# A change to a kernel

A Trainium2 kernel in Tile for eight cores. Each change is traced through the code before it is run; then its result is given, and at the end why.

## The inputs

From the reference program:

~~~python
kernel_name = 'mk_perceiver_d1_seqx_r8_f3d151'
~~~

The reference program's inputs, by name, type and shape, before any split over the cores:

~~~text
x: bfloat16 [32, 32, 256]
ctx_512: bfloat16 [32, 257, 64]
L0_xattn_Wq: bfloat16 [2048, 256]
L0_xattn_w_kc_q: bfloat16 [16, 128, 192]
L0_xattn_w_kc_kv: bfloat16 [16, 128, 64]
L0_xattn_W_qr: bfloat16 [16, 192, 64]
L0_xattn_W_kr: bfloat16 [16, 64, 64]
L0_xattn_Wo: bfloat16 [256, 2048]
L0_attn_wq_codes: bfloat16 [256, 2048]
L0_attn_wq_scales: bfloat16 [8, 2048]
L0_attn_bq: bfloat16 [2048]
L0_attn_wk_codes: bfloat16 [256, 2048]
L0_attn_wk_scales: bfloat16 [8, 2048]
L0_attn_bk: bfloat16 [2048]
L0_attn_wv_codes: bfloat16 [256, 2048]
L0_attn_wv_scales: bfloat16 [8, 2048]
L0_attn_bv: bfloat16 [2048]
L0_attn_wo_codes: bfloat16 [2048, 256]
L0_attn_wo_scales: bfloat16 [64, 256]
L0_attn_bo: bfloat16 [256]
L0_ffn_router_weight: bfloat16 [64, 256]
L0_ffn_gate_up_proj: bfloat16 [64, 256, 192]
L0_ffn_down_proj: bfloat16 [64, 96, 256]
~~~

## The kernel

This version passes the check below.

~~~python
import numpy as np
import concourse.bass as bass
from concourse import mybir
from concourse.kernels.custom_comms.mesh import tile_mesh_allgather_device
from concourse.masks import make_identity
BF = mybir.dt.bfloat16
F16 = mybir.dt.float16
F32 = mybir.dt.float32
ACT = mybir.ActivationFunctionType
OP = mybir.AluOpType
AX = mybir.AxisListType
ALL = ("core_a", "core_b", "hbm")
GROUPS = [list(range(8))]
def input_shard_spec():
    return {
        "x": (ALL, None, None),
        "ctx_512": (ALL, None, None),
        "L0_xattn_Wq": (ALL, None),
        "L0_xattn_w_kc_q": (ALL, None, None),
        "L0_xattn_w_kc_kv": (ALL, None, None),
        "L0_xattn_W_qr": (ALL, None, None),
        "L0_xattn_W_kr": (ALL, None, None),
        "L0_xattn_Wo": (None, ALL),
        "L0_attn_wq_codes": (None, ALL),
        "L0_attn_wq_scales": (None, ALL),
        "L0_attn_wk_codes": (None, ALL),
        "L0_attn_wk_scales": (None, ALL),
        "L0_attn_wv_codes": (None, ALL),
        "L0_attn_wv_scales": (None, ALL),
        "L0_attn_wo_codes": (ALL, None),
        "L0_attn_wo_scales": (ALL, None),
    }
def _dram(ap, offset, dims):
    base = ap[tuple(slice(None) for _ in ap.shape)]
    return bass.AP(base.tensor, offset, dims)
def _rope():
    dim, n = 64, 257
    inv = 1.0 / 10000.0 ** (np.arange(0, dim, 2, dtype=np.float32) / dim)
    fr = np.arange(n, dtype=np.float32)[:, None] * inv[None, :]
    sin = np.repeat(np.sin(fr), 2, axis=-1)
    cos = np.repeat(np.cos(fr), 2, axis=-1)
    sin[:, :32] *= -1.0
    return np.concatenate([cos, sin], axis=1).astype(np.float32)
def kernel(tc, ins, outs):
    nc = tc.nc
    out = outs[0]
    rope_d = nc.inline_tensor(_rope(), name="rope_tab")
    pre = np.zeros((8, 8), np.float32)
    for p in range(8):
        pre[p, :p] = 1.0 / 128.0
    pre_d = nc.inline_tensor(pre, name="pre_tab")
    E = mybir.EngineType
    with (
        tc.sbuf_pool(name="const", bufs=1) as cp,
        tc.sbuf_pool(name="wk", bufs=2) as wk,
        tc.psum_pool(name="ps", bufs=3) as ps,
        tc.manual_schedule(engines={E.PE, E.Activation, E.DVE}),
    ):
        turn = [0]
        def bank(k=None, dt=F32):
            if k is None:
                k = turn[0] % 7
                turn[0] += 1
            return ps.tile([128, 512 if dt == F32 else 1024], dt, name="bank", tag=f"bank{k}", bufs=1)
        accb = ps.tile([128, 512], F32, name="accb", tag="acc", bufs=1)
        def spin(n, bk=None):
            dst = accb[:, 256:512] if bk is None else bank(bk)[:, 0:256]
            for _ in range(n):
                nc.tensor.matmul(dst, lhsT=zz[:, 0:128], rhs=zz[:], start=True, stop=True)
        def spin_into(n, into):
            for _ in range(n):
                nc.tensor.matmul(into, lhsT=zz[:, 0:128], rhs=zz[:], start=False, stop=False)
        def split(hi, lo, src):
            nc.scalar.copy(out=hi, in_=src)
            nc.vector.tensor_tensor(out=lo, in0=src, in1=hi, op=OP.subtract)
        def gather(dst, src, stream):
            tile_mesh_allgather_device(tc, dst, src, "R p f -> S p R f", replica_groups=GROUPS, stream=stream)
        def load(dst, src):
            return nc.sync.dma_start(out=dst, in_=src)
        pid = nc.sync.partition_id()
        bz = cp.tile([128, 2304], BF, name="bz")
        zz = cp.tile([128, 256], BF, name="zz")
        nc.vector.memset(zz[:], 0.0)
        spin(10)
        nc.vector.memset(bz[:], 0.0)
        x_sb = cp.tile([128, 256], BF, name="x_sb")
        wq = cp.tile([128, 2, 256], BF, name="wq")
        wkq = cp.tile([128, 2, 192], BF, name="wkq")
        wkr = cp.tile([64, 2, 64], BF, name="wkr")
        wqr = cp.tile([96, 2, 2, 64], BF, name="wqr")
        nc.scalar.dma_start(out=wkq[:], in_=ins["L0_xattn_w_kc_q"][:, :, :].rearrange("h k q -> k h q"))
        nc.scalar.dma_start(out=x_sb[:], in_=ins["x"][:, :, :].flatten().rearrange("(p f) -> p f", p=128))
        half = cp.tile([128, 1], F32, name="half")
        nc.vector.memset(half[:], -0.5)
        dummy = cp.tile([128, 1], F32, name="dummy")
        nc.scalar.activation(out=dummy[:], in_=half[:], func=ACT.Exp)
        load(wqr[:], ins["L0_xattn_W_qr"][:, :, :].rearrange("h (c q) r -> q h c r", c=2))
        load(wkr[:], ins["L0_xattn_W_kr"][:, :, :].rearrange("h d r -> d h r"))
        load(wq[:], ins["L0_xattn_Wq"][:, :].rearrange("(h k) d -> k h d", h=2))
        ctx = ins["ctx_512"]
        kv = cp.tile([128, 4, 2, 64], BF, name="kv")
        for c in range(2):
            load(kv[:, :, c, :], ctx[:, 128 * c:128 * c + 128, :].rearrange("b p d -> p b d"))
        tab = cp.tile([128, 2, 128], F32, name="tab")
        load(tab[:], rope_d[0:256, :].rearrange("(c p) f -> p c f", c=2))
        wkv = cp.tile([128, 2, 64], BF, name="wkv")
        nc.scalar.dma_start(out=wkv[:], in_=ins["L0_xattn_w_kc_kv"][:, :, :].rearrange("h k d -> k h d"))
        wo = cp.tile([128, 2, 256], BF, name="wo")
        nc.scalar.dma_start(out=wo[:], in_=ins["L0_xattn_Wo"][:, :].rearrange("(c o) k -> o c k", c=2))
        kvx = cp.tile([128, 4, 64], BF, name="kvx")
        load(kvx[:], _dram(ctx, 256 * 64, [[0, 128], [257 * 64, 4], [1, 64]]))
        tabx = cp.tile([128, 128], F32, name="tabx")
        load(tabx[:], _dram(rope_d, 256 * 128, [[0, 128], [1, 128]]))
        cod = cp.tile([128, 4, 2, 256], BF, name="cod", tag="s9")
        scales = {}
        for i, n in enumerate("qkv"):
            load(cod[:, i], ins[f"L0_attn_w{n}_codes"][:, :].rearrange("(p c) f -> p c f", c=2))
            scales[n] = cp.tile([128, 256], BF, name=f"scales_{n}")
            load(scales[n][:], _dram(ins[f"L0_attn_w{n}_scales"], 0, [[256, 8], [0, 16], [1, 256]]))
        load(cod[:, 3], ins["L0_attn_wo_codes"][:, :].rearrange("(h k) f -> k h f", h=2))
        scales["o"] = cp.tile([128, 2, 256], BF, name="scales_o")
        for h in range(2):
            load(scales["o"][:, h, :], _dram(ins["L0_attn_wo_scales"], h * 4 * 256, [[256, 4], [0, 32], [1, 256]]))
        load(bz[0:1, 0:2048], ins["L0_attn_bq"][:].unsqueeze(0))
        load(bz[0:1, 2048:2304], ins["L0_attn_bo"][:].unsqueeze(0))
        bv = cp.tile([16, 128], BF, name="bv")
        load(bv[:], ins["L0_attn_bv"][:].rearrange("(h k) -> h k", h=16))
        rw = cp.tile([64, 256], BF, name="rw")
        load(rw[:], ins["L0_ffn_router_weight"][:, :])
        prem = cp.tile([128, 8], F32, name="prem")
        load(prem[:], pre_d[bass.ds(pid, 1), :].to_broadcast([128, 8]))
        idf = cp.tile([128, 128], F32, name="idf")
        make_identity(nc, idf[:])
        ones = cp.tile([128, 128], BF, name="ones")
        nc.vector.memset(ones[:], 1.0)
        e0 = cp.tile([128, 128], BF, name="e0")
        nc.vector.memset(e0[:], 0.0)
        nc.vector.memset(e0[0:1, :], 1.0)
        idb = cp.tile([128, 128], BF, name="idb")
        nc.vector.tensor_copy(out=idb[:], in_=idf[:])
        def norm_s(xin):
            st = wk.tile([128, 6], F32, name="bnst", tag="bnst")
            nc.vector.bn_stats(out=st[:], in_=xin)
            mv = wk.tile([128, 2], F32, name="bnmv", tag="bnmv")
            nc.vector.bn_aggr(out=mv[:], in_=st[:])
            rs = wk.tile([128, 1], F32, name="rstd", tag="rstd")
            nc.vector.tensor_scalar(out=mv[:, 1:2], in0=mv[:, 1:2], scalar1=1e-5, scalar2=None, op0=OP.add)
            op = nc.gpsimd.tensor_tensor(out=rs[:], in0=mv[:, 1:2], in1=half[:], op=OP.pow)
            return mv, rs, op
        def norm_x(xin, mv, rs):
            xn = wk.tile([128, 256], F32, name="xn", tag="xn", bufs=1)
            nc.vector.tensor_scalar(out=xn[:], in0=xin, scalar1=mv[:, 0:1], scalar2=rs[:], op0=OP.subtract, op1=OP.mult)
            return xn
        def norm_a(xin):
            mv, rs, _ = norm_s(xin)
            return norm_x(xin, mv, rs)
        def norm_b(xn, name, dt=BF, bk=5):
            pt = bank(bk)
            for c in range(2):
                nc.tensor.transpose(pt[:, 128 * c:128 * c + 128], xn[:, c:256:2], idf[:])
            hi = cp.tile([128, 2, 128], dt, name=name + "_hi")
            lo = cp.tile([128, 2, 128], BF, name=name + "_lo")
            split(hi[:].rearrange("p c t -> p (c t)"), lo[:].rearrange("p c t -> p (c t)"), pt[:, :256])
            return hi, lo
        mv1, rs1, pow1 = norm_s(x_sb[:])
        kdx = cp.tile([128, 4, 2, 64], F32, name="kdx", tag="s10")
        kcx = cp.tile([128, 4, 64], F32, name="kcx", tag="r1")
        rtx = cp.tile([128, 4, 64], F32, name="rtx", tag="r2")
        with tc.issue_after(pow1.ins):
            nc.gpsimd.tensor_tensor(out=kcx[:], in0=kvx[:], in1=tabx[:, 0:64].unsqueeze(1).to_broadcast([128, 4, 64]), op=OP.mult)
            for a, b in ((0, 32), (32, 0)):
                nc.gpsimd.tensor_tensor(out=rtx[:, :, a:a + 32], in0=kvx[:, :, b:b + 32], in1=tabx[:, 64 + a:96 + a].unsqueeze(1).to_broadcast([128, 4, 32]), op=OP.mult)
        kc = cp.tile([128, 4, 2, 64], F32, name="kc", tag="s7")
        rt = cp.tile([128, 4, 2, 64], F32, name="rt", tag="s8")
        kd = cp.tile([128, 4, 2, 2, 64], F32, name="kd", tag="s0")
        flat2 = lambda t: t.rearrange("p a b -> p (a b)")
        wrt = cp.tile([64, 512], BF, name="wrt")
        pk = bank(dt=BF)
        for h in range(2):
            for c in range(2):
                o = 96 * (2 * h + c)
                nc.tensor.transpose(pk[0:64, o:o + 96], wqr[:, h, c, :], idb[0:96, 0:96])
        for h in range(2):
            nc.tensor.transpose(pk[0:64, 384 + 64 * h:448 + 64 * h], wkr[:, h, :], idb[0:64, 0:64])
        nc.vector.tensor_copy(out=wrt[:], in_=pk[0:64, 0:512])
        xn1 = norm_x(x_sb[:], mv1, rs1)
        wkqt = cp.tile([96, 4, 128], BF, name="wkqt")
        pq_ = bank(dt=BF)
        for h in range(2):
            for c in range(2):
                o = 128 * (2 * h + c)
                nc.tensor.transpose(pq_[0:96, o:o + 128], wkq[:, h, 96 * c:96 * c + 96], idb[:])
        t1 = cp.tile([96, 2, 4, 64], BF, name="t1")
        p1 = bank()
        for h in range(2):
            for c in range(2):
                o = 64 * (2 * h + c)
                nc.tensor.matmul(p1[0:96, o:o + 64], lhsT=wrt[:, 96 * (2 * h + c):96 * (2 * h + c) + 96], rhs=wrt[:, 384 + 64 * h:448 + 64 * h], start=True, stop=True)
        nc.vector.tensor_copy(out=flat2(wkqt[:]), in_=pq_[0:96, 0:512])
        split(flat2(t1[:, 0]), flat2(t1[:, 1]), p1[0:96, 0:256])
        t2 = cp.tile([128, 2, 2, 64], BF, name="t2")
        p2_ = bank()
        for h in range(2):
            for k, (l, c) in enumerate(((0, 0), (0, 1), (1, 0), (1, 1))):
                nc.tensor.matmul(p2_[:, 64 * h:64 * h + 64], lhsT=wkqt[:, 2 * h + c, :], rhs=t1[:, l, 2 * h + c, :], start=(k == 0), stop=(k == 3))
        x1h, x1l = norm_b(xn1, "xa")
        nc.vector.tensor_tensor(out=kc[:], in0=kv[:], in1=tab[:, :, 0:64].unsqueeze(1).to_broadcast([128, 4, 2, 64]), op=OP.mult)
        split(flat2(t2[:, 0]), flat2(t2[:, 1]), p2_[:, 0:128])
        a_mine = cp.tile([128, 2, 2, 128], BF, name="a_mine")
        pa = bank()
        for c in range(2):
            for h in range(2):
                o = 128 * c + 64 * h
                for l in range(2):
                    nc.tensor.matmul(pa[:, o:o + 64], lhsT=wq[:, h, c:256:2], rhs=t2[:, l, h, :], start=(l == 0), stop=(l == 1))
        for a, b in ((0, 32), (32, 0)):
            nc.vector.tensor_tensor(out=rt[:, :, :, a:a + 32], in0=kv[:, :, :, b:b + 32], in1=tab[:, :, 64 + a:96 + a].unsqueeze(1).to_broadcast([128, 4, 2, 32]), op=OP.mult)
        split(flat2(a_mine[:, 0]), flat2(a_mine[:, 1]), pa[:, 0:256])
        def rope_add(b):
            nc.vector.tensor_tensor(out=kd[:, b], in0=kc[:, b].unsqueeze(2).to_broadcast([128, 2, 2, 64]), in1=rt[:, b].unsqueeze(2).to_broadcast([128, 2, 2, 64]), op=OP.add)
        wot = cp.tile([128, 2, 256], BF, name="wot")
        pw = bank(dt=BF)
        for h in range(2):
            for c in range(2):
                nc.tensor.transpose(pw[:, 256 * h + 128 * c:256 * h + 128 * c + 128], wo[:, c, 128 * h:128 * h + 128], idb[:])
        a_all = cp.tile([128, 8, 2, 2, 128], BF, name="a_all", tag="s3")
        gather(a_all[:].rearrange("p r l c m -> p r (l c m)"), a_mine[:].rearrange("p l c m -> p (l c m)"), "a")
        nc.scalar.copy(out=wot[:].rearrange("p h d -> p (h d)"), in_=pw[:, 0:512])
        for b in range(4):
            rope_add(b)
        kt_hi = cp.tile([128, 4, 258], BF, name="kt_hi")
        kt_lo = cp.tile([128, 4, 258], BF, name="kt_lo")
        ktp = []
        for bb in range(2):
            ktp.append(bank())
            for i in range(4):
                b, c = 2 * bb + i // 2, i % 2
                nc.tensor.transpose(ktp[bb][:, 128 * i:128 * i + 128], kd[:, b, c].rearrange("p r d -> p (r d)"), idf[:])
        b_mine = cp.tile([128, 2, 256], BF, name="b_mine")
        pb = bank()
        for h in range(2):
            nc.tensor.matmul(pb[64 * h:64 * h + 64, 0:256], lhsT=wkv[:, h, :], rhs=wot[:, h, :], start=True, stop=True)
        split(b_mine[:, 0], b_mine[:, 1], pb[:, 0:256])
        b_all = cp.tile([128, 8, 2, 256], BF, name="b_all", tag="s4")
        gather(b_all[:].rearrange("p r l m -> p r (l m)"), b_mine[:].rearrange("p l m -> p (l m)"), "b")
        trig = [i for i in nc.cur_bb.bb.instructions if "Trigger" in type(i).__name__][-1]
        w_mine = cp.tile([128, 4, 512], F16, name="w_mine", tag="s2")
        def dequant(i):
            n = "qkvo"[i]
            sc = scales[n][:] if n == "o" else scales[n][:].unsqueeze(1).to_broadcast([128, 2, 256])
            nc.vector.tensor_tensor(out=w_mine[:, i].rearrange("p (c f) -> p c f", c=2), in0=cod[:, i], in1=sc, op=OP.mult)
        nc.vector.tensor_tensor(out=kdx[:], in0=kcx[:].unsqueeze(2).to_broadcast([128, 4, 2, 64]), in1=rtx[:].unsqueeze(2).to_broadcast([128, 4, 2, 64]), op=OP.add)
        for bb in range(2):
            split(kt_hi[:, 2 * bb:2 * bb + 2, 0:256], kt_lo[:, 2 * bb:2 * bb + 2, 0:256], ktp[bb][:].rearrange("p (b k) -> p b k", b=2))
        px = bank()
        for b in range(4):
            nc.tensor.transpose(px[:, 2 * b:2 * b + 2], kdx[0:2, b].rearrange("p r d -> p (r d)"), idf[0:2, 0:2])
        split(kt_hi[:, :, 256:258], kt_lo[:, :, 256:258], px[:, 0:8].rearrange("p (b k) -> p b k", b=4))
        for i in range(4):
            dequant(i)
        spin(8)
        w_all = cp.tile([128, 8, 4, 2, 256], F16, name="w_all")
        gather(w_all[:].rearrange("p r l c m -> p r (l c m)"), w_mine[:].rearrange("p l m -> p (l m)"), "w")
        tri = cp.tile([128, 128], BF, name="tri")
        selm = cp.tile([128, 64, 32], BF, name="selm")
        selt = cp.tile([128, 8, 128], BF, name="selt")
        kv2 = cp.tile([128, 4, 2, 129], F16, name="kv2", tag="s9")
        kdx1 = cp.tile([128, 4, 65], F32, name="kdx1")
        with tc.issue_after(trig):
            nc.gpsimd.tensor_copy(out=kv2[:, :, :, 0:64], in_=kd[:, :, :, 0, :])
            nc.gpsimd.tensor_tensor(out=kv2[:, :, :, 65:129], in0=kd[:, :, :, 0, :], in1=kv2[:, :, :, 0:64], op=OP.subtract)
            nc.gpsimd.memset(kv2[:, :, :, 64:65], 1.0)
            nc.gpsimd.memset(kdx1[:, :, 64:65], 1.0)
            nc.gpsimd.tensor_copy(out=kdx1[:, :, 0:64], in_=kdx[:, :, 0, :])
            nc.gpsimd.memset(tri[:], 1.0)
            nc.gpsimd.affine_select(out=tri[:], in_=tri[:], compare_op=OP.is_gt, fill=0.0, base=0, pattern=[[1, 128]], channel_multiplier=-1)
            nc.gpsimd.tensor_copy(out=selm[:], in_=idb[:, 0:64].unsqueeze(2).to_broadcast([128, 64, 32]))
            nc.gpsimd.tensor_copy(out=selt[:], in_=prem[:].unsqueeze(2).to_broadcast([128, 8, 128]))
        qs = [cp.tile([128, 4, 8, 32], BF, name=f"qs{i}", tag=("s7", "s8")[i]) for i in range(2)]
        last = {}
        halves = [(slice(64 * s, 64 * s + 64), slice(64 - 64 * s, 128 - 64 * s)) for s in range(2)]
        pqs = {}
        def qa_mm(ph):
            for jj in range(2):
                pq = accb[:, 256 * jj:256 * jj + 256] if ph else bank(4 + jj)[:, 0:256]
                for j in range(2):
                    r = 4 * ph + 2 * jj + j
                    k = 0
                    for c in range(2):
                        for l, xx in ((0, x1h), (0, x1l), (1, x1h)):
                            last["qa"] = nc.tensor.matmul(pq[:, 128 * j:128 * j + 128], lhsT=a_all[:, r, l, c, :], rhs=xx[:, c, :], start=(k == 0), stop=(k == 5))
                            k += 1
                if ph == 0:
                    pqs[0, jj] = pq.rearrange("p (r b t) -> p b r t", r=2, b=4), slice(2 * jj, 2 * jj + 2)
            if ph == 1:
                pqs[1, 0] = accb[:].rearrange("p (r b t) -> p b r t", r=4, b=4), slice(4, 8)
        def qa_hi(ph):
            for jj in range(2 - ph):
                pqv, rs = pqs[ph, jj]
                for s, (hi, lo) in enumerate(halves):
                    nc.scalar.copy(out=qs[s][hi, :, rs, :], in_=pqv[hi])
        def qa_lo(ph):
            for s, (hi, lo) in enumerate(halves):
                for jj in range(2 - ph):
                    pqv, rs = pqs[ph, jj]
                    nc.vector.tensor_tensor(out=qs[s][lo, :, rs, :], in0=pqv[hi], in1=qs[s][hi, :, rs, :], op=OP.subtract)
        ct_hi = cp.tile([128, 8, 128], BF, name="ct_hi", tag="s5")
        ct_lo = cp.tile([128, 8, 128], BF, name="ct_lo", tag="s6")
        csb = cp.tile([128, 2, 4, 2, 64], F32, name="csb", tag="s1")
        st = [dict() for _ in range(8)]
        def s_mm(i):
            ph, b = divmod(i, 4)
            st[i]["sp"] = sp = [bank(2 * (i % 2) + s) for s in range(2)]
            for s in range(2):
                for k, kt in enumerate((kt_hi, kt_lo)):
                    nc.tensor.matmul(sp[s][:, 0:257], lhsT=qs[s][:, b, 4 * ph:4 * ph + 4, :].rearrange("p r t -> p (r t)"), rhs=kt[:, b, 0:257], start=(k == 0), stop=(k == 1))
        def s_max(i, mid=None):
            sp = st[i]["sp"]
            st[i]["nm"] = nm = wk.tile([128, 2], F32, name="nm", tag="nm", bufs=3)
            for s in range(2):
                nc.vector.tensor_reduce(out=nm[:, s:s + 1], in_=sp[s][:, 0:257], axis=AX.X, op=OP.max, negate=True)
                if s == 0 and mid is not None:
                    c_mul(mid)
        def s_exp(i, s):
            b, sp, nm = i % 4, st[i]["sp"], st[i]["nm"]
            if s == 0:
                st[i]["pp"] = wk.tile([128, 2, 258], F32, name="pp", tag="pp", bufs=3)
            pp = st[i]["pp"]
            nc.scalar.activation(out=pp[:, s, 0:257], in_=sp[s][:, 0:257], func=ACT.Exp, bias=nm[:, s:s + 1])
            if s == 1:
                st[i]["pr"] = pr = wk.tile([128, 2, 65], F32, name="pr", tag="pr", bufs=3)
                nc.gpsimd.tensor_tensor(out=pr[:], in0=kdx1[:, b:b + 1, :].to_broadcast([128, 2, 65]), in1=pp[:, :, 256:257].to_broadcast([128, 2, 65]), op=OP.mult)
        def t_mm(i):
            pp = st[i]["pp"]
            st[i]["tp"] = tp = bank(4 + i % 2)
            for s in range(2):
                for c in range(2):
                    nc.tensor.transpose(tp[:, 256 * s + 128 * c:256 * s + 128 * c + 128], pp[:, s, 128 * c:128 * c + 128], idf[:])
        def t_hi(i):
            st[i]["pth"] = pth = wk.tile([128, 4, 128], F16, name="pth", tag="pth", bufs=2)
            nc.scalar.copy(out=pth[:].rearrange("p c t -> p (c t)"), in_=st[i]["tp"][:, 0:512])
        def t_lo(i):
            st[i]["ptl"] = ptl = wk.tile([128, 4, 128], BF, name="ptl", tag="ptl", bufs=2)
            fl = lambda t: t[:].rearrange("p c t -> p (c t)")
            nc.vector.tensor_tensor(out=fl(ptl), in0=st[i]["tp"][:], in1=fl(st[i]["pth"]), op=OP.subtract)
        def pv_mm(i):
            b, pt = i % 4, (st[i]["pth"], st[i]["ptl"])
            st[i]["pc"] = pc = bank(6)
            for s in range(2):
                for k, (a, c, l) in enumerate(((0, 0, 0), (0, 0, 1), (0, 1, 1), (0, 1, 0), (1, 0, 0), (1, 1, 0))):
                    nc.tensor.matmul(pc[:, 65 * s:65 * s + 65 - l], lhsT=pt[a][:, 2 * s + c, :], rhs=kv2[:, b, c, 65 * l:65 + 64 * l], start=(k == 0), stop=(k == 5))
        def c_out(i):
            ph, b = divmod(i, 4)
            pcv = st[i]["pc"][:, 0:130].rearrange("p (s d) -> p s d", s=2)
            st[i]["cs"] = cs = wk.tile([128, 2, 65], F32, name="cs", tag="cs", bufs=3)
            nc.vector.tensor_tensor(out=cs[:], in0=pcv, in1=st[i]["pr"][:], op=OP.add)
        def c_mul(i):
            ph, b = divmod(i, 4)
            cs = st[i]["cs"]
            eng = nc.vector if i == 7 else nc.gpsimd
            rin = wk.tile([128, 2], F32, name="rin", tag="rin", bufs=3)
            nc.vector.reciprocal(out=rin[:], in_=cs[:, :, 64])
            eng.tensor_tensor(out=csb[:, ph, b], in0=cs[:, :, 0:64], in1=rin[:].unsqueeze(2).to_broadcast([128, 2, 64]), op=OP.mult)
        def ctr_mm(ph):
            st[ph]["pct"] = pct = bank(ph)
            for b in range(4):
                if ph == 1 and b == 3:
                    spin_into(3, po)
                nc.tensor.transpose(pct[:, 128 * b:128 * b + 128], csb[:, ph, b].rearrange("p s d -> p (s d)"), idf[:])
        def ctr_split(ph):
            dst = lambda t: t[:, 4 * ph:4 * ph + 4, :].rearrange("p l (b t) -> p b l t", b=4)
            split(dst(ct_hi), dst(ct_lo), st[ph]["pct"][:].rearrange("p (b l t) -> p b l t", b=4, l=4))
        po = accb[:, 0:256]
        def bo_mm(ph):
            if ph == 0:
                nc.tensor.matmul(po, lhsT=idb[:], rhs=x_sb[:], start=True, stop=False)
            mms = [(cc, r, l) for cc, l in ((ct_hi, 0), (ct_hi, 1), (ct_lo, 0)) for r in range(4 * ph, 4 * ph + 4)]
            for k, (cc, r, l) in enumerate(mms):
                nc.tensor.matmul(po, lhsT=cc[:, r, :], rhs=b_all[:, r, l, :], start=False, stop=(ph == 1 and k == 11))
        gu = cp.tile([128, 2, 2, 64, 96], BF, name="gu")
        wd = cp.tile([128, 16, 3, 256], BF, name="wd")
        gud = ins["L0_ffn_gate_up_proj"][:, :, :].rearrange("e (p c) (i f) -> c i p e f", c=2, i=2)
        dnd = ins["L0_ffn_down_proj"][:, :, :].rearrange("e i o -> (e i) o").rearrange("(g p j) o -> p g j o", p=128, j=3)
        qa_mm(0)
        qa_hi(0)
        qa_lo(0)
        qa_mm(1)
        s_mm(0)
        qa_hi(1)
        s_max(0)
        s_exp(0, 0)
        s_exp(0, 1)
        s_mm(1)
        s_max(1)
        qa_lo(1)
        prev = []
        for g in range(4):
            ld = [load(gu[:, c, i, 16 * g:16 * g + 16], gud[c, i, :, 16 * g:16 * g + 16]) for c in range(2) for i in range(2)]
            ld.append(load(wd[:, 4 * g:4 * g + 4], dnd[:, 4 * g:4 * g + 4]))
            for l in ld:
                src = last["qa"] if len(prev) < 2 else prev[-2]
                tc.add_manual_dep(l.ins, src.ins.name, mybir.DependencyInfo(mybir.DependencyClass.Sync, mybir.DependencyReason.DATA), reason="order")
                prev.append(l)
        for i in range(8):
            t_mm(i)
            if i < 6:
                s_mm(i + 2)
            if i >= 1:
                if i < 7:
                    s_max(i + 1, i - 3 if i >= 3 else None)
                t_lo(i - 1)
                pv_mm(i - 1)
                if i < 7:
                    s_exp(i + 1, 0)
                t_hi(i)
                if i < 7:
                    s_exp(i + 1, 1)
            else:
                s_exp(1, 0)
                t_hi(0)
                s_exp(1, 1)
            if i >= 2:
                c_out(i - 2)
            if i == 7:
                c_mul(4)
                c_mul(5)
                ctr_mm(0)
        t_lo(7)
        pv_mm(7)
        c_out(6)
        ctr_split(0)
        c_out(7)
        c_mul(6)
        c_mul(7)
        bo_mm(0)
        ctr_mm(1)
        spin_into(3, po)
        ctr_split(1)
        bo_mm(1)
        xr1 = cp.tile([128, 256], F32, name="xr1", tag="r1")
        mv2, rs2, _ = norm_s(po)
        nc.scalar.copy(out=xr1[:], in_=po)
        bvt = cp.tile([128, 16], BF, name="bvt")
        pbv = bank(dt=BF)
        nc.tensor.transpose(pbv[:, 0:16], bv[:], idb[0:16, 0:16])
        nc.scalar.copy(out=bvt[:], in_=pbv[:, 0:16])
        rwt = cp.tile([128, 2, 64], BF, name="rwt")
        pr = bank(dt=BF)
        for c in range(2):
            nc.tensor.transpose(pr[:, 64 * c:64 * c + 64], rw[:, c:256:2], idb[0:64, 0:64])
        nc.scalar.copy(out=rwt[:].rearrange("p c e -> p (c e)"), in_=pr[:, 0:128])
        def bvo(h0, h1):
            if h0 == 0:
                nc.tensor.matmul(po, lhsT=e0[:], rhs=bz[:, 2048:2304], start=True, stop=False)
            for h in range(h0, h1):
                nc.tensor.matmul(po, lhsT=bvt[:, h:h + 1].to_broadcast([128, 128]), rhs=w_all[:, h // 2, 3, h % 2, :], start=False, stop=False)
        spin(5, 0)
        bvo(0, 6)
        xn2 = norm_x(xr1[:], mv2, rs2)
        x2h, x2l = norm_b(xn2, "xb", F16)
        bvo(6, 9)
        xrs = cp.tile([128, 2, 256], BF, name="xrs")
        nc.gpsimd.tensor_copy(out=xrs[:, 0], in_=xr1[:])
        nc.gpsimd.tensor_tensor(out=xrs[:, 1], in0=xr1[:], in1=xrs[:, 0], op=OP.subtract)
        qh = [cp.tile([128, 16, 128], BF, name=f"qh{i}", tag=("s0", "s1")[i]) for i in range(2)]
        kh = [cp.tile([128, 16, 128], BF, name=f"kh{i}", tag=("s2", "s9")[i]) for i in range(2)]
        pqk = {}
        part = lambda t, q: t[:, 4 * q:4 * q + 4]
        def qk(q, wi, bk):
            pqk[q, wi] = pq = bank(bk)
            terms = [[(w_all[:, h // 2, wi, c, 128 * (h % 2):128 * (h % 2) + 128], xx[:, c, :]) for xx in (x2h, x2l) for c in range(2)] for h in range(4 * q, 4 * q + 4)]
            if wi == 0:
                for j in range(4):
                    terms[j].insert(0, (bz[:, 128 * (4 * q + j):128 * (4 * q + j) + 128], e0[:]))
            n = len(terms[0])
            order = [(j, i) for j in range(4) for i in range(n)]
            if (q, wi) == (0, 0):
                order = [(j, i) for i0, i1 in ((0, 1), (1, 3), (3, 5)) for j in range(4) for i in range(i0, i1)]
            for k, (j, i) in enumerate(order):
                l, rr = terms[j][i]
                nc.tensor.matmul(pq[:, 128 * j:128 * j + 128], lhsT=l, rhs=rr, start=(k == 0), stop=(k == len(order) - 1))
            nc.scalar.copy(out=part((qh, kh)[wi][0], q).rearrange("p h t -> p (h t)"), in_=pq[:])
        def qk_lo(q, wi):
            dst = (qh, kh)[wi]
            fl = lambda t: part(t, q).rearrange("p h t -> p (h t)")
            nc.vector.tensor_tensor(out=fl(dst[1]), in0=pqk[q, wi][:], in1=fl(dst[0]), op=OP.subtract)
        sst = {}
        nm2 = cp.tile([128, 16], F32, name="nm2")
        sm2 = cp.tile([128, 16], F32, name="sm2")
        p2 = cp.tile([128, 16, 32], F32, name="p2", tag="s7")
        p2u = cp.tile([128, 16, 32], F32, name="p2u", tag="s8")
        p2hl = cp.tile([128, 2, 16, 32], BF, name="p2hl", tag="s10")
        p2h, p2l = p2hl[:, 0], p2hl[:, 1]
        bc = lambda t, q: part(t, q).unsqueeze(2).to_broadcast([128, 4, 32])
        def scores(q, bk):
            sst[q] = bank(bk)
            for h in range(4):
                for i, (a, b_) in enumerate(((0, 0), (1, 0), (0, 1))):
                    for b in range(4):
                        nc.tensor.matmul(sst[q][32 * b:32 * b + 32, 32 * h:32 * h + 32], lhsT=qh[a][:, 4 * q + h, 32 * b:32 * b + 32], rhs=kh[b_][:, 4 * q + h, 32 * b:32 * b + 32], start=(i == 0), stop=(i == 2), tile_position=(0, 32 * b))
        sv = lambda q: sst[q][:, 0:128].rearrange("p (h k) -> p h k", h=4)
        def sm_a(q):
            sm_a1(q)
            sm_a2(q)
        def sm_a1(q):
            s3 = sv(q)
            nc.vector.tensor_reduce(out=part(nm2, q), in_=s3, axis=AX.X, op=OP.max)
        def sm_a2(q):
            nc.vector.tensor_tensor(out=part(p2, q), in0=sv(q), in1=bc(nm2, q), op=OP.subtract)
        def sm_e(q):
            nc.scalar.activation(out=part(p2, q), in_=part(p2, q), func=ACT.Exp, scale=float(128.0 ** -0.5))
        def sm_b(q):
            sm_b1(q)
            sm_b2(q)
            sm_b3(q)
        def sm_b1(q):
            nc.vector.tensor_reduce(out=part(sm2, q), in_=part(p2, q), axis=AX.X, op=OP.add)
            nc.vector.reciprocal(out=part(sm2, q), in_=part(sm2, q))
        def sm_b2(q):
            nc.vector.tensor_tensor(out=part(p2, q), in0=part(p2, q), in1=bc(sm2, q), op=OP.mult)
        def sm_b3(q):
            nc.vector.transpose(out=part(p2u, q).rearrange("p h q -> p (h q)"), in_=part(p2, q).rearrange("p h q -> p (h q)"))
        def sm_d(q):
            nc.scalar.copy(out=part(p2h, q), in_=part(p2u, q))
            nc.gpsimd.tensor_tensor(out=part(p2l, q), in0=part(p2u, q), in1=part(p2h, q), op=OP.subtract)
        vt = cp.tile([128, 2, 2048], BF, name="vt", tag="s3")
        vh, vl = vt[:, 0], vt[:, 1]
        pvb = {}
        def vproj(vv, bk):
            pvb[vv] = pvv = bank(bk)
            for j in range(2):
                for k, (xx, c) in enumerate(((x2h, 0), (x2h, 1), (x2l, 0), (x2l, 1))):
                    nc.tensor.matmul(pvv[:, 256 * j:256 * j + 256], lhsT=xx[:, c, :], rhs=w_all[:, 2 * vv + j, 2, c, :], start=(k == 0), stop=(k == 3))
            nc.scalar.copy(out=vh[:, 512 * vv:512 * vv + 512], in_=pvv[:])
        def v_lo(vv):
            sl = slice(512 * vv, 512 * vv + 512)
            nc.vector.tensor_tensor(out=vl[:, sl], in0=pvb[vv][:], in1=vh[:, sl], op=OP.subtract)
        ot = cp.tile([128, 2, 16, 128], BF, name="ot", tag="s4")
        oh, ol = ot[:, 0], ot[:, 1]
        pob = {}
        def pv2(h0, h1, bks, base=None):
            if bks:
                pob[h0] = [bank(k) for k in bks]
            base = h0 if base is None else base
            for h in range(h0, h1):
                for i, (v, p) in enumerate(((vh, p2h), (vl, p2h), (vh, p2l))):
                    for b in range(4):
                        nc.tensor.matmul(pob[base][b][:, 32 * (h - base):32 * (h - base) + 32], lhsT=v[32 * b:32 * b + 32, 128 * h:128 * h + 128], rhs=p[32 * b:32 * b + 32, h, :], start=(i == 0), stop=(i == 2), tile_position=(32 * b, 0))
        def o_hi(h0, h1, b):
            nc.scalar.copy(out=oh[:, h0:h1, 32 * b:32 * b + 32], in_=pob[h0][b][:, 0:32 * (h1 - h0)].rearrange("p (h q) -> p h q", q=32))
        def o_lo(h0, h1, b):
            sl = lambda t: t[:, h0:h1, 32 * b:32 * b + 32]
            nc.vector.tensor_tensor(out=sl(ol), in0=pob[h0][b][:, 0:32 * (h1 - h0)].rearrange("p (h q) -> p h q", q=32), in1=sl(oh), op=OP.subtract)
        def oproj(h0, h1, lo):
            o = (oh, ol)[lo]
            for h in range(h0, h1):
                nc.tensor.matmul(po, lhsT=o[:, h, :], rhs=w_all[:, h // 2, 3, h % 2, :], start=False, stop=(h == 15 and lo == 1))
        qk(0, 0, 0)
        qk_lo(0, 0)
        qk(0, 1, 1)
        qk_lo(0, 1)
        qk(1, 0, 2)
        qk_lo(1, 0)
        scores(0, 5)
        sm_a(0)
        qk(1, 1, 3)
        qk_lo(1, 1)
        sm_e(0)
        sm_b(0)
        qk(2, 0, 0)
        qk_lo(2, 0)
        scores(1, 6)
        sm_a(1)
        qk(2, 1, 1)
        qk_lo(2, 1)
        sm_e(1)
        sm_d(0)
        sm_b(1)
        qk(3, 0, 2)
        qk_lo(3, 0)
        scores(2, 5)
        sm_a(2)
        qk(3, 1, 3)
        qk_lo(3, 1)
        sm_e(2)
        vproj(0, 4)
        sm_d(1)
        sm_b1(2)
        v_lo(0)
        bvo(9, 12)
        scores(3, 6)
        sm_a1(3)
        sm_b2(2)
        sm_a2(3)
        sm_b3(2)
        sm_e(3)
        vproj(1, 0)
        sm_d(2)
        sm_b1(3)
        v_lo(1)
        sm_b2(3)
        sm_b3(3)
        pv2(0, 4, (5, 3, 2, 1))
        vproj(2, 4)
        pv2(4, 8, None, 0)
        for b in range(4):
            o_hi(0, 8, b)
            o_lo(0, 8, b)
            if b == 1:
                v_lo(2)
        sm_d(3)
        vproj(3, 0)
        v_lo(3)
        for i in range(2):
            nc.tensor.matmul(po, lhsT=idb[:], rhs=xrs[:, i], start=False, stop=False)
        oproj(0, 8, 0)
        bvo(12, 16)
        pv2(8, 12, (6, 4, 5, 3))
        for b in range(4):
            o_hi(8, 12, b)
            o_lo(8, 12, b)
        oproj(0, 8, 1)
        pv2(12, 16, (2, 1, 0, 6))
        for b in range(4):
            o_hi(12, 16, b)
            o_lo(12, 16, b)
        oproj(8, 12, 0)
        oproj(8, 12, 1)
        oproj(12, 16, 0)
        oproj(12, 16, 1)
        nc.scalar.activation(out=dummy[:], in_=half[:], func=ACT.Silu)
        xr2 = cp.tile([128, 256], F32, name="xr2", tag="r2")
        mv3, rs3, _ = norm_s(po)
        nc.scalar.copy(out=xr2[:], in_=po)
        xn3 = norm_x(xr2[:], mv3, rs3)
        spin(9, 0)
        x3h, x3l = norm_b(xn3, "xc")
        hub = [cp.tile([128, 10, 384], BF, name="hub0", tag="s3"), cp.tile([128, 6, 384], BF, name="hub1", tag="s4")]
        hu = lambda g: hub[g // 10][:, g % 10, :]
        def gate_up(g):
            gate_mm(g)
            hu_mul(g)
        pus = {}
        def gate_mm(g):
            pg, pu_ = bank(2 * (g % 3)), bank(2 * (g % 3) + 1)
            for i in range(2):
                for j in range(3):
                    for c in range(2):
                        nc.tensor.matmul((pg, pu_)[i][:, 128 * j:128 * j + 128], lhsT=gu[:, c, i, 4 * g:4 * g + 4, :].rearrange("p e f -> p (e f)")[:, j:384:3], rhs=x3h[:, c, :], start=(c == 0), stop=(c == 1))
            pus[g] = pu_, (sg := wk.tile([128, 384], BF, name="sg", tag="sg", bufs=3))
            nc.scalar.activation(out=sg[:], in_=pg[:, 0:384], func=ACT.Silu)
        def hu_mul(g):
            nc.vector.tensor_tensor(out=hu(g), in0=pus[g][0][:, 0:384], in1=pus[g][1][:], op=OP.mult)
        gate_mm(0)
        pl = bank(6)
        for i in range(4):
            nc.tensor.matmul(pl[:, 0:64], lhsT=(x3h, x3l)[i // 2][:, i % 2, :], rhs=rwt[:, i % 2, :], start=(i == 0), stop=(i == 3))
        lg = cp.tile([128, 64], F32, name="lg")
        nc.vector.tensor_copy(out=lg[:], in_=pl[:, 0:64])
        m8 = cp.tile([128, 8], F32, name="m8")
        nc.vector.max(out=m8[:], in_=lg[:])
        mask = cp.tile([128, 64], BF, name="mask")
        nc.vector.tensor_scalar(out=mask[:], in0=lg[:], scalar1=m8[:, 7:8], scalar2=None, op0=OP.is_ge)
        nm8 = cp.tile([128, 1], F32, name="nm8")
        nc.vector.tensor_scalar(out=nm8[:], in0=m8[:, 0:1], scalar1=-0.5, scalar2=None, op0=OP.mult)
        hu_mul(0)
        gate_up(1)
        th = cp.tile([128, 64], F32, name="th")
        nc.scalar.activation(out=th[:], in_=lg[:], func=ACT.Tanh, bias=nm8[:], scale=0.5)
        ex = cp.tile([128, 64], F32, name="ex")
        nc.vector.tensor_scalar(out=ex[:], in0=th[:], scalar1=-1.0, scalar2=1.0, op0=OP.mult, op1=OP.add)
        nc.vector.reciprocal(out=ex[:], in_=ex[:])
        nc.vector.scalar_tensor_tensor(out=ex[:], in0=th[:], scalar=1.0, in1=ex[:], op0=OP.add, op1=OP.mult)
        gate_up(2)
        pcn = bank(6)
        nc.tensor.matmul(pcn[:, 0:64], lhsT=ones[:], rhs=mask[:], start=True, stop=True)
        cnt = cp.tile([128, 64], BF, name="cnt")
        nc.vector.tensor_copy(out=cnt[:], in_=pcn[:, 0:64])
        cnt_all = cp.tile([128, 8, 64], BF, name="cnt_all")
        gather(cnt_all[:], cnt[:], "c")
        wm = cp.tile([128, 64], F32, name="wm")
        wsum = cp.tile([128, 1], F32, name="wsum")
        nc.vector.scalar_tensor_tensor(out=wm[:], in0=ex[:], scalar=1.0, in1=mask[:], op0=OP.mult, op1=OP.mult, accum_out=wsum[:])
        nc.vector.reciprocal(out=wsum[:], in_=wsum[:])
        nc.vector.tensor_scalar(out=wm[:], in0=wm[:], scalar1=wsum[:], scalar2=None, op0=OP.mult)
        NPRE = 10
        for g in range(3, NPRE):
            gate_up(g)
        pcs = bank(6)
        nc.tensor.matmul(pcs[:, 0:64], lhsT=tri[:], rhs=mask[:], start=True, stop=False)
        for r in range(8):
            nc.tensor.matmul(pcs[:, 0:64], lhsT=selt[:, r, :], rhs=cnt_all[:, r, :], start=False, stop=(r == 7))
        wf = cp.tile([128, 2, 64], BF, name="wf")
        for i in range(2):
            nc.vector.scalar_tensor_tensor(out=wf[:, i], in0=pcs[:, 0:64], scalar=127.5, in1=wm[:], op0=OP.is_lt, op1=OP.mult)
        gate_up(NPRE)
        pwt = bank(6, dt=BF)
        nc.tensor.transpose(pwt[:, 0:128], wf[:].rearrange("p i e -> p (i e)"), idb[:])
        wt = cp.tile([128, 128], BF, name="wt")
        nc.vector.tensor_copy(out=wt[:], in_=pwt[:, 0:128])
        wbc = cp.tile([128, 16, 128], BF, name="wbc", tag="s1")
        py = accb[:, 0:128]
        def wsel(q):
            pbc = bank(6)
            for j in range(4):
                g = 4 * q + j
                nc.tensor.matmul(pbc[:, 128 * j:128 * j + 128], lhsT=selm[:, 4 * g:4 * g + 4, :].rearrange("p e m -> p (e m)"), rhs=wt[:], start=True, stop=True)
            nc.scalar.copy(out=wbc[:, 4 * q:4 * q + 4].rearrange("p g t -> p (g t)"), in_=pbc[:])
        def hmul(g):
            h3 = hu(g).rearrange("p (j t) -> p j t", j=3)
            nc.vector.tensor_tensor(out=h3, in0=h3, in1=wbc[:, g:g + 1, :].to_broadcast([128, 3, 128]), op=OP.mult)
        def down(g, dst, c):
            for j in range(3):
                nc.tensor.matmul(dst, lhsT=hu(g)[:, 128 * j:128 * j + 128], rhs=wd[:, g, j, 128 * c:128 * c + 128], start=(g == 0 and j == 0), stop=(g == 15 and j == 2))
        nh = nd = 0
        for k, g in enumerate(range(NPRE + 1, 16)):
            gate_up(g)
            if k < 4:
                wsel(k)
            for _ in range(3):
                if nh < min(4 * (k + 1), 16):
                    hmul(nh)
                    nh += 1
            while k > 0 and nd < nh - 3:
                down(nd, py, 0)
                nd += 1
        while nh < 16:
            hmul(nh)
            nh += 1
        y_mine = cp.tile([128, 2, 128], BF, name="y_mine")
        y_all = cp.tile([128, 8, 2, 128], BF, name="y_all", tag="s0")
        od = out[:, :, :].rearrange("(r b) s d -> (b s) r d", r=8)
        py1 = bank(2)[:, 0:128]
        n1 = 0
        while nd < 16:
            if n1 < 3:
                down(n1, py1, 1)
                n1 += 1
            down(nd, py, 0)
            nd += 1
        for g in range(n1, 16):
            down(g, py1, 1)
        for c, p in enumerate((py, py1)):
            nc.vector.tensor_tensor(out=y_mine[:, c], in0=p, in1=xr2[:, 128 * c:128 * c + 128], op=OP.add)
            gather(y_all[:, :, c, :], y_mine[:, c], f"y{c}")
        nc.sync.dma_start(out=od, in_=y_all[:].rearrange("p r c d -> p r (c d)"))
~~~

## The check

Each version is built for the chip and then run in the instruction-level simulator with its race detector on. The run must end, and the outputs must be finite and agree with the reference within bounds. A version can fail by a data race, a semaphore race, a deadlock, NaN or inf, wrong values, a read of memory that it has not written, or a refusal by the build. The simulator fills memory that was never written with NaN and refuses most reads of bytes that still belong to an earlier tile. Tile gives a tile its slot at its first write; tiles of one tag take their slots in the order in which the code first writes them, while other ready work may be reordered; a deadlock over slots is found when the kernel is built. The race detector takes semaphore waits and drains, with what follows from them, as order. Queue order serves between TensorE's matmuls and transposes, except in the row-tile case below; on another engine it does not order a compute instruction's write after an earlier compute instruction's read, whatever the distance. It also counts as data races, when nothing orders them, two engines on one PSUM bank and 32-partition quadrant, reads included; two matmuls from different row tiles of one tiling mode into one bank and quadrant; and two Pool instructions in which different Q7 cores both read or both write the same 16 partitions, the cores being counted from each operand's start partition. A wait on an engine's compute instruction covers its earlier compute instructions. Most reads of SBUF or PSUM bytes last written under another tensor's name are refused, padding included.

## Change 1, to the kernel above

~~~diff
--- before.py
+++ after.py
@@ -78,11 +78,9 @@
         def load(dst, src):
             return nc.sync.dma_start(out=dst, in_=src)
         pid = nc.sync.partition_id()
-        bz = cp.tile([128, 2304], BF, name="bz")
         zz = cp.tile([128, 256], BF, name="zz")
         nc.vector.memset(zz[:], 0.0)
         spin(10)
-        nc.vector.memset(bz[:], 0.0)
         x_sb = cp.tile([128, 256], BF, name="x_sb")
         wq = cp.tile([128, 2, 256], BF, name="wq")
         wkq = cp.tile([128, 2, 192], BF, name="wkq")
@@ -121,6 +119,8 @@
         scales["o"] = cp.tile([128, 2, 256], BF, name="scales_o")
         for h in range(2):
             load(scales["o"][:, h, :], _dram(ins["L0_attn_wo_scales"], h * 4 * 256, [[256, 4], [0, 32], [1, 256]]))
+        bz = cp.tile([128, 2304], BF, name="bz")
+        nc.gpsimd.memset(bz[:], 0.0)
         load(bz[0:1, 0:2048], ins["L0_attn_bq"][:].unsqueeze(0))
         load(bz[0:1, 2048:2304], ins["L0_attn_bo"][:].unsqueeze(0))
         bv = cp.tile([16, 128], BF, name="bv")
@@ -162,18 +162,15 @@
             lo = cp.tile([128, 2, 128], BF, name=name + "_lo")
             split(hi[:].rearrange("p c t -> p (c t)"), lo[:].rearrange("p c t -> p (c t)"), pt[:, :256])
             return hi, lo
-        mv1, rs1, pow1 = norm_s(x_sb[:])
         kdx = cp.tile([128, 4, 2, 64], F32, name="kdx", tag="s10")
         kcx = cp.tile([128, 4, 64], F32, name="kcx", tag="r1")
         rtx = cp.tile([128, 4, 64], F32, name="rtx", tag="r2")
-        with tc.issue_after(pow1.ins):
-            nc.gpsimd.tensor_tensor(out=kcx[:], in0=kvx[:], in1=tabx[:, 0:64].unsqueeze(1).to_broadcast([128, 4, 64]), op=OP.mult)
-            for a, b in ((0, 32), (32, 0)):
-                nc.gpsimd.tensor_tensor(out=rtx[:, :, a:a + 32], in0=kvx[:, :, b:b + 32], in1=tabx[:, 64 + a:96 + a].unsqueeze(1).to_broadcast([128, 4, 32]), op=OP.mult)
         kc = cp.tile([128, 4, 2, 64], F32, name="kc", tag="s7")
         rt = cp.tile([128, 4, 2, 64], F32, name="rt", tag="s8")
         kd = cp.tile([128, 4, 2, 2, 64], F32, name="kd", tag="s0")
         flat2 = lambda t: t.rearrange("p a b -> p (a b)")
+        def rope_add(b):
+            nc.vector.tensor_tensor(out=kd[:, b], in0=kc[:, b].unsqueeze(2).to_broadcast([128, 2, 2, 64]), in1=rt[:, b].unsqueeze(2).to_broadcast([128, 2, 2, 64]), op=OP.add)
         wrt = cp.tile([64, 512], BF, name="wrt")
         pk = bank(dt=BF)
         for h in range(2):
@@ -183,29 +180,33 @@
         for h in range(2):
             nc.tensor.transpose(pk[0:64, 384 + 64 * h:448 + 64 * h], wkr[:, h, :], idb[0:64, 0:64])
         nc.vector.tensor_copy(out=wrt[:], in_=pk[0:64, 0:512])
-        xn1 = norm_x(x_sb[:], mv1, rs1)
         wkqt = cp.tile([96, 4, 128], BF, name="wkqt")
         pq_ = bank(dt=BF)
         for h in range(2):
             for c in range(2):
                 o = 128 * (2 * h + c)
                 nc.tensor.transpose(pq_[0:96, o:o + 128], wkq[:, h, 96 * c:96 * c + 96], idb[:])
+        nc.scalar.copy(out=flat2(wkqt[:]), in_=pq_[0:96, 0:512])
+        mv1, rs1, pow1 = norm_s(x_sb[:])
+        with tc.issue_after(pow1.ins):
+            nc.gpsimd.tensor_tensor(out=kcx[:], in0=kvx[:], in1=tabx[:, 0:64].unsqueeze(1).to_broadcast([128, 4, 64]), op=OP.mult)
+            for a, b in ((0, 32), (32, 0)):
+                nc.gpsimd.tensor_tensor(out=rtx[:, :, a:a + 32], in0=kvx[:, :, b:b + 32], in1=tabx[:, 64 + a:96 + a].unsqueeze(1).to_broadcast([128, 4, 32]), op=OP.mult)
         t1 = cp.tile([96, 2, 4, 64], BF, name="t1")
         p1 = bank()
         for h in range(2):
             for c in range(2):
                 o = 64 * (2 * h + c)
                 nc.tensor.matmul(p1[0:96, o:o + 64], lhsT=wrt[:, 96 * (2 * h + c):96 * (2 * h + c) + 96], rhs=wrt[:, 384 + 64 * h:448 + 64 * h], start=True, stop=True)
-        nc.vector.tensor_copy(out=flat2(wkqt[:]), in_=pq_[0:96, 0:512])
         split(flat2(t1[:, 0]), flat2(t1[:, 1]), p1[0:96, 0:256])
         t2 = cp.tile([128, 2, 2, 64], BF, name="t2")
         p2_ = bank()
         for h in range(2):
             for k, (l, c) in enumerate(((0, 0), (0, 1), (1, 0), (1, 1))):
                 nc.tensor.matmul(p2_[:, 64 * h:64 * h + 64], lhsT=wkqt[:, 2 * h + c, :], rhs=t1[:, l, 2 * h + c, :], start=(k == 0), stop=(k == 3))
-        x1h, x1l = norm_b(xn1, "xa")
+        xn1 = norm_x(x_sb[:], mv1, rs1)
+        split(flat2(t2[:, 0]), flat2(t2[:, 1]), p2_[:, 0:128])
         nc.vector.tensor_tensor(out=kc[:], in0=kv[:], in1=tab[:, :, 0:64].unsqueeze(1).to_broadcast([128, 4, 2, 64]), op=OP.mult)
-        split(flat2(t2[:, 0]), flat2(t2[:, 1]), p2_[:, 0:128])
         a_mine = cp.tile([128, 2, 2, 128], BF, name="a_mine")
         pa = bank()
         for c in range(2):
@@ -213,29 +214,30 @@
                 o = 128 * c + 64 * h
                 for l in range(2):
                     nc.tensor.matmul(pa[:, o:o + 64], lhsT=wq[:, h, c:256:2], rhs=t2[:, l, h, :], start=(l == 0), stop=(l == 1))
-        for a, b in ((0, 32), (32, 0)):
-            nc.vector.tensor_tensor(out=rt[:, :, :, a:a + 32], in0=kv[:, :, :, b:b + 32], in1=tab[:, :, 64 + a:96 + a].unsqueeze(1).to_broadcast([128, 4, 2, 32]), op=OP.mult)
+        a, b = 0, 32
+        nc.vector.tensor_tensor(out=rt[:, :, :, a:a + 32], in0=kv[:, :, :, b:b + 32], in1=tab[:, :, 64 + a:96 + a].unsqueeze(1).to_broadcast([128, 4, 2, 32]), op=OP.mult)
         split(flat2(a_mine[:, 0]), flat2(a_mine[:, 1]), pa[:, 0:256])
-        def rope_add(b):
-            nc.vector.tensor_tensor(out=kd[:, b], in0=kc[:, b].unsqueeze(2).to_broadcast([128, 2, 2, 64]), in1=rt[:, b].unsqueeze(2).to_broadcast([128, 2, 2, 64]), op=OP.add)
+        a_all = cp.tile([128, 8, 2, 2, 128], BF, name="a_all", tag="s3")
+        gather(a_all[:].rearrange("p r l c m -> p r (l c m)"), a_mine[:].rearrange("p l c m -> p (l c m)"), "a")
+        a, b = 32, 0
+        nc.vector.tensor_tensor(out=rt[:, :, :, a:a + 32], in0=kv[:, :, :, b:b + 32], in1=tab[:, :, 64 + a:96 + a].unsqueeze(1).to_broadcast([128, 4, 2, 32]), op=OP.mult)
+        kt_hi = cp.tile([128, 4, 258], BF, name="kt_hi")
+        kt_lo = cp.tile([128, 4, 258], BF, name="kt_lo")
+        def kt_half(bb):
+            ktp = bank()
+            for i in range(4):
+                b, c = 2 * bb + i // 2, i % 2
+                nc.tensor.transpose(ktp[:, 128 * i:128 * i + 128], kd[:, b, c].rearrange("p r d -> p (r d)"), idf[:])
+            split(kt_hi[:, 2 * bb:2 * bb + 2, 0:256], kt_lo[:, 2 * bb:2 * bb + 2, 0:256], ktp[:].rearrange("p (b k) -> p b k", b=2))
         wot = cp.tile([128, 2, 256], BF, name="wot")
         pw = bank(dt=BF)
         for h in range(2):
             for c in range(2):
                 nc.tensor.transpose(pw[:, 256 * h + 128 * c:256 * h + 128 * c + 128], wo[:, c, 128 * h:128 * h + 128], idb[:])
-        a_all = cp.tile([128, 8, 2, 2, 128], BF, name="a_all", tag="s3")
-        gather(a_all[:].rearrange("p r l c m -> p r (l c m)"), a_mine[:].rearrange("p l c m -> p (l c m)"), "a")
+        x1h, x1l = norm_b(xn1, "xa", bk=6)
         nc.scalar.copy(out=wot[:].rearrange("p h d -> p (h d)"), in_=pw[:, 0:512])
         for b in range(4):
             rope_add(b)
-        kt_hi = cp.tile([128, 4, 258], BF, name="kt_hi")
-        kt_lo = cp.tile([128, 4, 258], BF, name="kt_lo")
-        ktp = []
-        for bb in range(2):
-            ktp.append(bank())
-            for i in range(4):
-                b, c = 2 * bb + i // 2, i % 2
-                nc.tensor.transpose(ktp[bb][:, 128 * i:128 * i + 128], kd[:, b, c].rearrange("p r d -> p (r d)"), idf[:])
         b_mine = cp.tile([128, 2, 256], BF, name="b_mine")
         pb = bank()
         for h in range(2):
@@ -244,23 +246,22 @@
         b_all = cp.tile([128, 8, 2, 256], BF, name="b_all", tag="s4")
         gather(b_all[:].rearrange("p r l m -> p r (l m)"), b_mine[:].rearrange("p l m -> p (l m)"), "b")
         trig = [i for i in nc.cur_bb.bb.instructions if "Trigger" in type(i).__name__][-1]
+        kt_half(0)
+        kt_half(1)
+        nc.vector.tensor_tensor(out=kdx[:], in0=kcx[:].unsqueeze(2).to_broadcast([128, 4, 2, 64]), in1=rtx[:].unsqueeze(2).to_broadcast([128, 4, 2, 64]), op=OP.add)
+        px = bank()
+        for b in range(4):
+            nc.tensor.transpose(px[:, 2 * b:2 * b + 2], kdx[0:2, b].rearrange("p r d -> p (r d)"), idf[0:2, 0:2])
+        split(kt_hi[:, :, 256:258], kt_lo[:, :, 256:258], px[:, 0:8].rearrange("p (b k) -> p b k", b=4))
         w_mine = cp.tile([128, 4, 512], F16, name="w_mine", tag="s2")
         def dequant(i):
             n = "qkvo"[i]
             sc = scales[n][:] if n == "o" else scales[n][:].unsqueeze(1).to_broadcast([128, 2, 256])
             nc.vector.tensor_tensor(out=w_mine[:, i].rearrange("p (c f) -> p c f", c=2), in0=cod[:, i], in1=sc, op=OP.mult)
-        nc.vector.tensor_tensor(out=kdx[:], in0=kcx[:].unsqueeze(2).to_broadcast([128, 4, 2, 64]), in1=rtx[:].unsqueeze(2).to_broadcast([128, 4, 2, 64]), op=OP.add)
-        for bb in range(2):
-            split(kt_hi[:, 2 * bb:2 * bb + 2, 0:256], kt_lo[:, 2 * bb:2 * bb + 2, 0:256], ktp[bb][:].rearrange("p (b k) -> p b k", b=2))
-        px = bank()
-        for b in range(4):
-            nc.tensor.transpose(px[:, 2 * b:2 * b + 2], kdx[0:2, b].rearrange("p r d -> p (r d)"), idf[0:2, 0:2])
-        split(kt_hi[:, :, 256:258], kt_lo[:, :, 256:258], px[:, 0:8].rearrange("p (b k) -> p b k", b=4))
-        for i in range(4):
-            dequant(i)
-        spin(8)
+        dequant(0)
+        dequant(1)
+        spin(7)
         w_all = cp.tile([128, 8, 4, 2, 256], F16, name="w_all")
-        gather(w_all[:].rearrange("p r l c m -> p r (l c m)"), w_mine[:].rearrange("p l m -> p (l m)"), "w")
         tri = cp.tile([128, 128], BF, name="tri")
         selm = cp.tile([128, 64, 32], BF, name="selm")
         selt = cp.tile([128, 8, 128], BF, name="selt")
@@ -393,6 +394,9 @@
         s_mm(1)
         s_max(1)
         qa_lo(1)
+        dequant(2)
+        dequant(3)
+        gather(w_all[:].rearrange("p r l c m -> p r (l c m)"), w_mine[:].rearrange("p l m -> p (l m)"), "w")
         prev = []
         for g in range(4):
             ld = [load(gu[:, c, i, 16 * g:16 * g + 16], gud[c, i, :, 16 * g:16 * g + 16]) for c in range(2) for i in range(2)]
~~~

### Trace

1. Hunks in order.
- `bz` and its zeroing move from DVE at the top to `nc.gpsimd.memset(bz[:], 0.0)`, just before the two `bz` row loads.
- `norm_s(x_sb[:])` and the Pool block that writes `kcx`/`rtx` move below the `pq_` transposes. `rope_add` is defined earlier.
- `wkqt` is now copied by ScalarE.
- `xn1` moves down, before the `t2` split, which now precedes `kc`.
- The `rt` write is split around gather "a", which moves up.
- `norm_b(xn1, "xa", bk=6)` follows the `wo` transposes.
- `kt_half(bb)` does each half's transposes and split, after gather "b".
- `kdx` and `px` come before `w_mine`. `dequant(0)` and `dequant(1)` stay, and `spin(8)` becomes `spin(7)`.
- `dequant(2)`, `dequant(3)` and gather "w" move after `qa_lo(1)`, which is after the code that writes `kv2` (tag s9, also the tag of `cod`).

2. `bz` on Pool. The memset covers [128, 2304] bf16 in SBUF, a legal target for GpSimd. The loads into `bz[0:1, ...]` are DMA writes after a Pool write of the same tile, so Tile places a wait. The SP queue then holds later loads behind that wait, but the memset has no producer, so it always finishes. The first readers are `qk` and `bvo(0, 6)`, much later. DVE loses one early instruction, and `half` and `zz` keep their own writers.

3. Names and order in the norm. `pow1` is now created after `pq_`, and `with tc.issue_after(pow1.ins)` follows it directly. `norm_s` reads `half`, written by DVE far above. `norm_x` reads `mv1` and `rs1`, and `xn1` is defined before `norm_b` uses it. DVE runs bn_stats, bn_aggr and the add, then the `t1` low half, then `xn1`, which waits for Pool's pow. Pow needs only the DVE results already issued, so no loop forms. The Pool `kcx`/`rtx` writes read loaded tiles only.

4. `wkqt` on ScalarE. `nc.scalar.copy(out=flat2(wkqt[:]), in_=pq_[0:96, 0:512])` reads bf16 PSUM. The Trainium skill's PSUM page allows ScalarE reads of any dtype at an element-aligned address, and the output is SBUF. The `p2_` matmuls read `wkqt` as stationary after it. Next on ScalarE is the `t1` high copy, which waits for `p1`. No ScalarE instruction in front needs a later one.

5. Banks from `turn`. `pk`=0, `pq_`=1, `p1`=2, `p2_`=3, `pa`=4, `pw`=5. The norm takes 6 explicitly, `pb` takes turn 6 = bank 6, the `kt_half` calls take 7%7=0 and 8%7=1, and `px` takes 2. Ten turns are used; the former order also used ten (`ktp` twice, `pb`, `px`), so `pbv` and `pr` still get 3 and 4. Does `pb` in bank 6 collide with the norm's tile? Its matmuls are the first write of a new tile under tag bank6, so they wait for the release of the norm tile, whose accessors end with the DVE `lo` subtract. That subtract depends only on PE transposes in front of `pb` and the ScalarE copy. It closes without a cycle.
- Bank 0: `pk` is read by the `wrt` copy, long before `kt_half(0)`. Bank 5: `pw` is read by the `wot` copy, before `qa_mm(0)` takes banks 4 and 5.

6. `rt` and `rope_add`. Columns 0:32 are written with `a, b = 0, 32`, columns 32:64 with `a, b = 32, 0`. Table columns are 64:96 and 96:128, as in the former loop. Both precede the four `rope_add` calls, so `kd` reads 64 written columns. `kt_half` transposes `kd[:, b, c]` for bb=0 at (0,0),(0,1),(1,0),(1,1) and for bb=1 at b=2,3, all written. Its split fills `kt_hi[:, 2*bb:2*bb+2, 0:256]`; columns 256:258 come from `px`. `s_mm` reads 0:257. The values are unchanged.

7. Gather "a" earlier. It follows the `split` of `a_mine`, so both halves are written. `trig` is still taken after gather "b", with no other gather between, so it names the same trigger. The body of the gather function is not printed.

8. The s9 tag. Pool's first `kv2` write, `nc.gpsimd.tensor_copy(out=kv2[:, :, :, 0:64], ...)`, is traced before `dequant(2)` and `dequant(3)`, which still read `cod[:, i]`. With bufs=1, can `kv2` overwrite `cod`, or can the wait lock up? The slot is granted at the first write, and the release of `cod` depends on all its accessors, later-traced ones included. So the Pool copy waits for `dequant(3)` on DVE, and the overwrite is closed.

9. Does `dequant(3)` need anything behind that copy? DVE in front of it: `qa_lo(0)`, `s_max(0)`, `s_max(1)`, `qa_lo(1)`. These need `qa_mm` (from `a_all` and `x1h`/`x1l`), ScalarE's `qa_hi`, and `s_mm(0)` and `s_mm(1)` from `qs` and `kt_hi`/`kt_lo`. The `kt` tail needs `kdx`, hence `kcx` and `rtx`, Pool work tied to `pow1` and not to `kv2`. `qs` takes s7 and s8 from `kc` and `rt`, whose readers are the `rope_add` calls. None reads `kv2`, `kdx1`, `tri`, `selm` or `selt`.
- `s_exp(0, 1)` puts `pr` on Pool, reading `kdx1`. Its first consumer is `c_out(0)`, at trip i=2, after `dequant(3)`.
- `pv_mm(0)` first reads `kv2` at trip i=1. On PE it stands after `s_mm(1)`, so PE has already fed DVE.
- Pool is not in `manual_schedule`, so Tile places the copy once the release can be met. Gather "a" must already be scheduled for `dequant(3)` to be, so its trigger cannot land behind the copy. The order is acyclic.

10. Gather "w". All four slices of `w_mine` are written by then: 0 and 1 early, 2 and 3 directly in front. `w_all` is first read in `bvo(0, 6)`, after the attention loop, behind the gather's completion. `kh[0]` takes s2 later and waits for the gather's read of `w_mine`. `kh[1]` takes s9 after the last `pv_mm`. Printed lines show no dependence of the `gu`/`wd` loads on gather "w"; they hang on `last["qa"]`.

11. `spin(7)` writes `accb[:, 256:512]` with zeros; `qa_mm(1)` starts its groups fresh there. One fewer spin touches no value. SBUF totals stay the same, as no tile grows.

12. Weighing. No fault has followed from the printed lines. The riskiest access is Pool's `kv2` write under tag s9 ahead of two later reads of `cod`. It is closed by the release that waits for `dequant(3)`, and by the fact that no instruction in front of `dequant(3)` uses `kv2`. The remaining doubt is a slot deadlock in the builder, or the unseen gather body. The forecast is that the version passes.

Verdict before the run: it passes the check (chance of passing: 77 in 100).

### Result

The version passed the check.

## Why change 1 passed

A near version deadlocked:

~~~text
concourse.bass_interp.DeadlockException: Deadlock detected!
Tile bank_268 (needed by I-269, InstMatmult from kernel.py::160) is waiting for a slot of tag 'bank5' of pool 'ps' (bufs=1); all of that tag's slots are held by bank_263.
If the tiles on a line above must be live at the same time, raise bufs= for their tag or give some of them another tag.
Core 0, ins I-270, InstMatmult from kernel.py::160 deadlocked waiting for instruction I-269, InstMatmult from kernel.py::160 to start in instruction I-270
Core 0, ins I-273, InstTensorCopy from kernel.py::74 deadlocked waiting for instruction I-269, InstMatmult from kernel.py::160 to complete in instruction I-273
[cut]
~~~

From that version to this one:

~~~diff
--- before.py
+++ after.py
@@ -235,5 +235,5 @@
             for c in range(2):
                 nc.tensor.transpose(pw[:, 256 * h + 128 * c:256 * h + 128 * c + 128], wo[:, c, 128 * h:128 * h + 128], idb[:])
-        x1h, x1l = norm_b(xn1, "xa")
+        x1h, x1l = norm_b(xn1, "xa", bk=6)
         nc.scalar.copy(out=wot[:].rearrange("p h d -> p (h d)"), in_=pw[:, 0:512])
         for b in range(4):
~~~

The break could have come at `norm_b`, which now stands between the `wo` transposes and the copy that empties them. Six `bank()` turns precede it (`pk`, `pq_`, `p1`, `p2_`, `pa`, `pw`), so `pw` holds bank 5, which is also the default `bk=5`.

The near version called `norm_b(xn1, "xa")`. Its message says a matmul waits for tag `bank5`, held by `bank_263`, and that an InstTensorCopy waits for I-269. Counted from the hunk headers, line 160 is the transpose in `norm_b` and line 74 is the first line of `split`, so `bank_268` is `pt`; `bank_263` is `pw`, the only earlier tile of tag `bank5`. `pw` is released only after `nc.scalar.copy(out=wot[:]...` has read it. That copy stands behind `split`'s ScalarE copy, which needs the blocked transposes. `manual_schedule` lists PE and Activation, so their order is the written one, and the cycle is closed. Nothing reaches a chip.

`bk=6` takes a bank not used by any turn so far. `pb`, turn 6, then waits only for `norm_b`'s own split, which is written ahead of it.

In the kernel before the change, `norm_b` in bank 5 came before `pw`, so `pw` waited for readers already issued.

The deciding rule comes from the code and the message: with engine order fixed by `manual_schedule`, a one-slot tag needs its old tile's last reader written ahead of every instruction on that reader's engine that the new tile blocks.

The trace in hindsight. The forecast was right. Step 5 decided it: it lists `pw`=5, the norm in 6 and `pb` in 6, and closes the bank 6 wait. It does not test `wot`'s copy standing behind `norm_b`'s split, the order that makes a bank other than 5 necessary, and step 12 names `kv2` over `cod` as the riskiest access.

No step in it fails. Recounted, the ten turns give banks 0 to 6, then 0, 1, 2, and `pbv` and `pr` get 3 and 4.

Steps 7 and 10 rested on the gather body, which is not printed; steps 8 and 9 on how Tile releases a slot and places Pool work. The pass settles the doubt about a slot deadlock in this build.

To carry over. When a call that takes a fixed PSUM bank tag is moved, recount the rotating tags at its new place. Check that the last reader of that bank's previous tile is written ahead of every same-engine instruction that the new tile would block.
